# A change to a kernel

A Trainium2 kernel in raw Bass. Each change is traced through the code before it is run; then its result is given, and at the end why.

## The inputs

From the reference program:

~~~python
kernel_name = 'mk_pixart_seq_d1_seqx_r2_87c654'
~~~

The reference program's inputs, by name, type and shape:

~~~text
x: float32 [16, 224, 512]
cond_1024: float32 [16, 512]
ctx_1024: float32 [16, 750, 512]
L0_xcond_W_mod: float32 [512, 3072]
L0_xcond_b_mod: float32 [3072]
L0_xcond_W_qkv: float32 [512, 1536]
L0_xcond_b_qkv: float32 [1536]
L0_xcond_W_proj: float32 [512, 512]
L0_xcond_b_proj: float32 [512]
L0_xcond_W_qc: float32 [512, 512]
L0_xcond_b_qc: float32 [512]
L0_xcond_W_kvc: float32 [512, 1024]
L0_xcond_b_kvc: float32 [1024]
L0_xcond_W_cproj: float32 [512, 512]
L0_xcond_b_cproj: float32 [512]
L0_xcond_W_mlp1: float32 [512, 2048]
L0_xcond_b_mlp1: float32 [2048]
L0_xcond_W_mlp2: float32 [2048, 512]
L0_xcond_b_mlp2: float32 [512]
~~~

## The kernel

This version passes the check below. Parts that the changes do not touch are left out, as marked.

~~~python
from contextlib import ExitStack
import concourse.bass as bass
from concourse import mybir
ALU = mybir.AluOpType
ACT = mybir.ActivationFunctionType
F32 = mybir.dt.float32
F32R = mybir.dt.float32r
AX_X = mybir.AxisListType.X
P = 128
B, N, H = 16, 224, 512
S = 750
NH, HD = 16, 32
# ... lines 13 to 16 left out
ST, SN = 6, S // 6
# ... lines 18 to 22 left out
GT = 4
# ... lines 24 to 54 left out
    def sem(name):
        sems.append(nc.alloc_semaphore(f"{phase}_{name}"))
        return sems[-1]
# ... lines 58 to 64 left out
        self.nc, self.phase, self.at, self.end = nc, phase, at, end
# ... lines 66 to 69 left out
        at, self.at = self.at, self.at + (4 * words + 31) // 32 * 32
# ... lines 71 to 100 left out
def self_phase(nc, x, cond_t, w_mod, b_mod, w_qkv, b_qkv_t, w_proj, b_proj, w_qc, b_qc_t, gates, x1, qc, mod_t,
               context, w_kvc, b_kvc_t, wqkv, wqkv_raw, wkv, wkv_raw, c_in, seam, ident, neg_half, eps):
    with ExitStack() as ctx:
        sb, ps, sem = alloc(nc, ctx, "self")
# ... lines 105 to 176 left out
        xT_ps, xT_v, xT_h, xT_l = sem("xT_ps"), sem("xT_v"), sem("xT_h"), sem("xT_l")
# ... lines 178 to 216 left out
        FILL = [[("c", 1, 1), ("k", 0, 0)], [("k", 0, 1)], [("k", 1, 0)], [("k", 1, 1)],
# ... lines 218 to 233 left out
        INVERSE_AT, MEAN_AT = (6, NH + 5), (7, NH + 7)
# ... lines 235 to 244 left out
        def early_division(step):
            return step >= -2 and step != 2
# ... lines 247 to 426 left out
        def _(pe):
# ... lines 428 to 437 left out
            def channels(kind, o, c, m, w, first_chunk, src, done, halves=None):
                at = (first_chunk + m) * P
                for k in range(KC):
                    if halves is not None and k % 2 == 0:
                        pe.wait_ge(xT_l, halves.n(2, k // 2 + 1))
# ... lines 443 to 660 left out
        def _(dve):
            def stats(b, src, ready, value, st, mv, s_stats, s_mv):
# ... lines 663 to 668 left out
                for t in range(QT):
                    last = dve.bn_aggr(mv[:, t], st[:, t])
                last.then_inc(s_mv, 1)
            def neg_mean(b, mv, rs, nm, s_rstd, s_nmr):
                dve.wait_ge(s_rstd, b.n(1, 1))
                dve.scalar_tensor_tensor(out=nm[:], in0=mv[:, :, 0], scalar=-1.0, in1=rs[:], op0=ALU.mult, op1=ALU.mult).then_inc(s_nmr, 1)
            def modulate(b, c):
                bank = FIRST_TX[c] if b.c == 0 else tx_ps
                if c == 0:
                    wait(dve, xT_l, b.n(2, 0))
                dve.wait_ge(xT_ps, b.n(2, c + 1))
                for k in range(2):
                    m = 2 * c + k
                    last = dve.tensor_scalar(xv[:, m], bank[:, k * N:(k + 1) * N], mod_t[:, KC + m, b.c:b.c + 1],
                                             mod_t[:, m, b.c:b.c + 1], ALU.mult, ALU.add)
# ... lines 684 to 718 left out
            def neg_mean_context(o):
                dve.wait_ge(rstd_c, o + 1)
                dve.scalar_tensor_tensor(out=nm_c[:], in0=mv_c[:, :, 0], scalar=-1.0, in1=rs_c[:], op0=ALU.mult, op1=ALU.mult).then_inc(nmr_c, 1)
# ... lines 722 to 747 left out
            def normalize(b, g):
# ... lines 749 to 753 left out
                dve.tensor_tensor(ou[:], or_ps[:, 0:N], rb[:], ALU.mult).then_inc(o_done, 1)
# ... lines 755 to 763 left out
            def body(b, att, nxt, prv, old):
                z, y2, far_b = b.plus(-1), b.plus(-2), b.plus(2)
                for h in range(NH):
# ... lines 767 to 813 left out
                    for o in range(2):
# ... lines 815 to 818 left out
                        if seam_step(b, h) == MEAN_AT[o]:
                            neg_mean_context(o)
            def low_w(i):
                raw, high, low, factor = CHUNKS[i]
                dve.wait_ge(w_h, i + 1)
                dve.scalar_tensor_tensor(out=low, in0=raw, scalar=factor, in1=high.bitcast(F32), op0=ALU.mult,
# ... lines 825 to 856 left out
            dve.tensor_tensor(silu[:], cond[:], cond_i[:], ALU.mult).then_inc(silu_done, 1)
# ... lines 858 to 868 left out
            for c in range(2):
                at = slice(2 * c, 2 * c + 2)
                dve.wait_ge(xT_h, c + 1)
                dve.wait_ge(xT_v, c + 1)
                dve.tensor_tensor(xT[1][:, at], xv[:, at], xT[0][:, at].bitcast(F32), ALU.subtract).then_inc(xT_l, 1)
            dve.wait_ge(columns_in, 32)
            dve.tensor_scalar(bqs[:], bqkv[:, 0:KC], SCALE, None, ALU.mult)
            dve.tensor_scalar(bqcs[:], bqc[:], SCALE, None, ALU.mult).then_inc(bias_scaled, 1)
# ... lines 877 to 907 left out
        def _(act):
            def apply_ln(b, t, src, dst, rs, nm, s_nmr, s_out):
                act.wait_ge(s_nmr, b.n(1, 1))
                act.activation(dst[:, t], src[:, t], ACT.Identity, bias=nm[:, t:t + 1], scale=rs[:, t:t + 1]).then_inc(s_out, 1)
# ... lines 912 to 915 left out
            def normalize_context(o, t):
                act.wait_ge(nmr_c, o + 1)
                act.activation(c_in[:, t], c_in[:, t], ACT.Identity, bias=nm_c[:, t:t + 1], scale=rs_c[:, t:t + 1]).then_inc(chat_c, 1)
# ... lines 919 to 937 left out
            def high_k(i):
# ... lines 939 to 943 left out
                act.activation(seam.nat[0][:, g, c0:c0 + cn], k_bank(i)[:, 0:cn], ACT.Identity, bias=seam.bkv[:, g:g + 1]).then_inc(seam.k_h, 1)
            def high_x(b, c):
                act.wait_ge(xT_v, b.n(2, c + 1))
                wait(act, v_ps, b.n(2, 0))
                act.copy(xT[0][:, 2 * c:2 * c + 2], xv[:, 2 * c:2 * c + 2]).then_inc(xT_h, 1)
            def highs(b, c, ready, high, bias, first_chunk, dst):
                act.wait_ge(ready, b.n(2, c + 1))
                for m in range(2):
                    last = act.activation(dst[0][:, 2 * c + m], pj_ps[c][:, m * N:(m + 1) * N], ACT.Identity,
# ... lines 953 to 964 left out
            def high_o(b, g):
# ... lines 966 to 968 left out
                act.activation(oT[0][:, g], ou[:], ACT.Identity, bias=bqkv[:, 2 * KC + g:2 * KC + g + 1]).then_inc(oT_h, 1)
# ... lines 970 to 1036 left out
            def high_w(i):
                raw, high, _, factor = CHUNKS[i]
                act.wait_ge(w_in[i], 16)
                act.activation(high, raw, ACT.Identity, scale=factor).then_inc(w_h, 1)
            a = Batch(0)
            act.wait_ge(cond_in, 16)
            act.activation(cond_e[:], cond[:], ACT.Exp, scale=-1.0).then_inc(exp_done, 1)
# ... lines 1044 to 1071 left out
        def _(pool):
            def rstd(b, mv, ve, rs, s_mv, s_ve, s_rstd):
                pool.wait_ge(s_mv, b.n(1, 1))
                pool.tensor_tensor(ve[:], mv[:, :, 1], eps[0:QN, 0:QT], ALU.add).then_inc(s_ve, 1)
                pool.wait_ge(s_ve, b.n(1, 1))
                pool.tensor_tensor(rs[:], ve[:], neg_half[0:QN, 0:QT], ALU.pow).then_inc(s_rstd, 1)
            def low_x(b, c):
                at = slice(2 * c, 2 * c + 2)
                pool.wait_ge(xT_h, b.n(2, c + 1))
                pool.tensor_tensor(xT[1][:, at], xv[:, at], xT[0][:, at].bitcast(F32), ALU.subtract).then_inc(xT_l, 1)
                pool.wait_ge(xT_l, b.n(2, c + 1))
# ... lines 1083 to 1088 left out
            def residual(b, t):
# ... lines 1090 to 1094 left out
                pool.tensor_tensor(y[:, t], y[:, t], gate[:], ALU.mult).then_inc(gated, 1)
# ... lines 1096 to 1106 left out
            def body(b, att, nxt, prv, old):
                a, z, y2, far_b = b.plus(1), b.plus(-1), b.plus(-2), b.plus(2)
                for h in range(NH):
# ... lines 1110 to 1112 left out
                    if h == 0 and old:
                        after_sums(b, h if b.c == B - 1 else -1)
                        rstd(y2, mv2, ve2, rs2, mvs2, vareps2, rstd2)
# ... lines 1116 to 1118 left out
                        low_x(far_b, 1)
                    for o, l in late(b, h, att, prv) if h > 0 or b.c != B - 1 else ():
                        sum_p(o, l)
                    if h == 14 and far(b):
                        after_sums(b, h)
                        low_x(far_b, 0)
                    if seam_step(b, h) in INVERSE_AT:
                        after_sums(b, h)
                        inverse_std_context(INVERSE_AT.index(seam_step(b, h)))
                    if h == 7 and far(b):
                        after_sums(b, h)
                        rstd(far_b, mv1, ve1, rs1, mvs1, vareps1, rstd1)
                        pool.wait_ge(rstd1, far_b.n(1, 1))
                    if b.c == B and h == 9:
                        pool.wait_ge(sum_ps, KC * B)
                        set_ones(pool, [seam.kst[0][:, j] for j in range(HPG)], seam.ones_set, 0)
                    if h in (12, 13) and prv:
                        after_sums(b, h)
                        residual(z, h - 12)
                        pool.wait_ge(summed, z.n(2, h - 11))
                    if b.c == B and h == 13:
                        rstd(z, mv2, ve2, rs2, mvs2, vareps2, rstd2)
                        pool.wait_ge(rstd2, z.n(1, 1))
            pool.memset(ident[:], 0.0)
            pool.memset(neg_half[:], -0.5)
            pool.memset(eps[:], EPS).then_inc(filled, 1)
            pool.memset(ones[:], 1.0).then_inc(constant, 1)
            pool.wait_ge(filled, 1)
            pool.affine_select(out=ident[:], in_=ident[:], compare_op=ALU.not_equal, fill=1.0, base=0,
                               pattern=[[-1, P]], channel_multiplier=1).then_inc(shaped, 1)
            pool.wait_ge(shaped, 1)
            pool.wait_ge(constant, 1)
            a = Batch(0)
            pool.memset(kst[TERMS * HD:ROWS, 1].bitcast(F32), 1.0).then_inc(odd_ones, 1)
            pool.wait_ge(odd_ones, 1)
            rstd(a, mv1, ve1, rs1, mvs1, vareps1, rstd1)
            pool.wait_ge(rstd1, 1)
            rstd(a.plus(1), mv1, ve1, rs1, mvs1, vareps1, rstd1)
            pool.wait_ge(rstd1, 2)
            for c in range(2):
                low_x(a.plus(1), c)
            bodies(body)
            pool.wait_ge(proj_ps, 2 * B)
            set_ones(pool, [seam.kst[1][:, j] for j in range(HPG)], seam.ones_set, 1)
EARLY_PIECES = 12
BANKS = ("sc0", "sc1", "sc2", "even", "tr0", "tr1", "odd", "or")
def both(ahead, behind):
    def program(eng):
        ahead(eng)
        behind(eng)
    return program
class First:
    def __init__(self, nc, sem, seam, low_at, wcp, mod_t, banks, pieces, x1, b_vc_t, b_cproj, b_mlp1_t):
        self.wcp, self.mod_t, self.b_vc_t, self.b_mlp1_t = wcp, mod_t, b_vc_t, b_mlp1_t
        self.x1 = x1.rearrange("b t n -> (b t) n")
        self.b_cproj = b_cproj.rearrange("(a n) -> a n", a=1).broadcast_to([P, H])
        at = seam.nat_at[0] + 4 * MLP
        self.high_end = at + 8 * KC * GN
        room = Room(nc, "mlp", at, self.high_end)
        low = room.take("xT_l", [P, KC, GN], F32R)
        self.o_raw = nc.alloc_sbuf_tensor_at("mlp_o_raw", [P, KC, GN], F32, offset=room.at)
        high = room.take("xT_h", [P, KC, GN], F32R)
        self.xT, self.oT = (high, low), (low, high)
        room = Room(nc, "mlp", seam.x_at + 4 * MLP + 4 * MLP // P * H, seam.kst_at)
        self.x2 = room.take("x2", [P, 2 * GT, H])
        self.x2_end = room.at
        rest = nc.alloc_sbuf_tensor_at("mlp_xv_first", [P, KC - 1, GN], F32, offset=low_at)
        self.xv = [room.take("xv_first0", [P, GN])[:]] + [rest[:, k] for k in range(KC - 1)]
        room = Room(nc, "mlp", low_at + 4 * MLP // P * H, seam.x_at)
        self.bcp, self.b1 = room.take("bcp", [P, H]), room.take("b1", [P, MLP // P])
        room = Room(nc, "mlp", seam.nat_at[0] - 320, seam.nat_at[0])
        self.st, self.mv = room.take("st", [P, GT, 6]), room.take("mv", [P, GT, 2])
        self.ve, self.rs, self.nm = (room.take(s, [P, GT]) for s in ("ve", "rs", "nm"))
        self.bv, self.turn, self.gelu_first = room.take("bv", [P, KC]), room.take("turn", [1, 1]), room.take("gelu_first", [1, 1])
        self.turned = (banks[0], banks[1], banks[2], banks[6])
        self.w_in = [sem(f"w_in{i}") for i in range(pieces)]
        self.w_h, self.w1_l, self.sum_ps, self.o_done = (sem(s) for s in ("w_h", "w1_l", "sum_ps", "o_done"))
        self.o_out = [sem(f"o_out{i}") for i in range(2)]
        self.bv_in, self.bcp_in, self.b1_in = sem("bv_in"), sem("bcp_in"), sem("b1_in")
        self.first_o, self.first_x = [sem(f"first_o{g}") for g in range(KC)], [sem(f"first_x{t}") for t in range(GT)]
        self.oT_h, self.oT_l, self.cp_ps, self.x_biased, self.x2_done = (sem(s) for s in ("oT_h", "oT_l", "cp_ps", "x_biased", "x2_done"))
        self.stats_done, self.mvs, self.vareps, self.rstd = (sem(s) for s in ("stats_done", "mvs", "vareps", "rstd"))
        self.nmr, self.xhat, self.xT_ps, self.xv_done = (sem(s) for s in ("nmr", "xhat", "xT_ps", "xv_done"))
        self.xT_h, self.xT_l = sem("xT_h"), sem("xT_l")
        self.pv_done, self.inverted = sem("pv_done"), sem("inverted")
def segments(u):
    found, at = [], u * P
    while at < (u + 1) * P:
        end = min((at // N + 1) * N, (u + 1) * P)
        found.append((at - u * P, end - u * P, at // N))
        at = end
    return found
def cross_phase(nc, ctx_in_dram, qc, o_dram, wkv, c_in, seam, pieces, ident, neg_half, eps, sems, banks, lead):
    sem = lambda name: sems(f"cross_{name}")
    ROWS = TERMS * HD + 2
    bkv, cT, nat = seam.bkv, seam.cT, seam.nat
    middle = Room(nc, "cross", seam.x_at + 4 * KC * S, seam.free_at)
    prT = middle.take("prT", [SN, HPG + 1, ST, N])
    prT_last = nc.alloc_sbuf_tensor_at("cross_prT_last", [SN, HPG - 1, ST, N], F32, offset=seam.low.at)
    kst = [[k[:, j] for j in range(HPG)] for k in (*seam.kst, seam.low.take("kst2", [ROWS, HPG, S], F32R))]
    psum = seam.low.take("psum", [SN, HPG + 1, N])
    qst = [*seam.qst, *(seam.low.take(f"qst{g}", [ROWS, HPG, N], F32R) for g in (2, 3))]
    fourth = [seam.room.take(f"kst3{j}", [ROWS, S], F32R) for j in range(3)]
    spare = Room(nc, "cross", seam.kst_at + 4 * KC * S, seam.nat_at[0])
    fourth.append(spare.take("kst33", [ROWS, S], F32R))
    kst.append([k[:] for k in fourth])
    rb = spare.take("rb", [P, N])
    small = Room(nc, "cross", lead.high_end, seam.nat_at[1])
    ou = small.take("ou", [P, 2, N])
    part = small.take("part", [SN, 2, N])
    mrow = [spare.take("mrow_h", [HPG * QT, QN], F32R), seam.low.take("mrow_l", [HPG * QT, QN], F32R)]
    parts = small.take("parts", [QN, 2, HPG, QT, 2])
    nmax = small.take("nmax", [QN, 2, HPG * QT])
    turn = small.take("turn", [1, 1])
    top = Room(nc, "cross", seam.qst_end, SBUF_END)
    vt = [seam.vt, top.take("vt1", [SN, ST, H])]
    ones = top.take("ones", [SN, HD])
    st, mv = top.take("st", [SN, ST, 6]), top.take("mv", [SN, ST, 2])
    ve, rs, nm = top.take("ve", [SN, ST]), top.take("rs", [SN, ST]), top.take("nm", [SN, ST])
    lead.ones, lead.rb, lead.ou = ones, rb, ou[:, 1]
    lead.last = [prT[:, HPG], *(prT_last[:, j] for j in range(HPG - 1))]
    *sc_ps, even_ps, tr0_ps, tr1_ps, odd_ps, or_ps = banks
    tr_ps = (tr0_ps, tr1_ps)
    R0 = 256
    w_in = lead.w_in
    w_h, w_l, w1_l = lead.w_h, sem("w_l"), lead.w1_l
    c_loaded = [sem(f"c_loaded{t}") for t in range(ST)]
    stats_done, mvs, vareps, rstd, nmr, chat = (sem(s) for s in ("stats_done", "mvs", "vareps", "rstd", "nmr", "chat"))
    cT_ps, cT_h, cT_l = seam.cT_ps, seam.cT_h, seam.cT_l
    k_ps, k_h, k_l = seam.k_ps, seam.k_h, seam.k_l
    v_ps, v_done = seam.v_ps, seam.v_done
    k_stacked = seam.k_stacked + [sem(f"k_stacked{g}") for g in range(2, KC)]
    q_stacked = seam.q_stacked + [sem(f"q_stacked{g}") for g in range(2, KC)]
    k_last = sem("k_last")
    scored = [sem(f"scored{u}") for u in range(3)]
    maxed, m_least, m_ps, m_h, m_row, m_in = (sem(s) for s in ("maxed", "m_least", "m_ps", "m_h", "m_row", "m_in"))
    st_ps, exped, pre_summed, p_summed, constant = (sem(s) for s in ("st_ps", "exped", "pre_summed", "p_summed", "constant"))
    rest_h, rest_l = sem("rest_h"), sem("rest_l")
    pv_done, inverted = lead.pv_done, lead.inverted
    sum_ps, o_done, o_out = lead.sum_ps, lead.o_done, lead.o_out
    STACK, QSTACK = 16 * HPG * TERMS, 16 * TERMS
    UNITS = (((0, 0, SHALF[0], 0),), ((1, 0, SHALF[0], 0),), ((0, SHALF[0], SHALF[1], 0), (1, SHALF[0], SHALF[1], SHALF[1])))
    FILL = [[("k", 0, 0)], [("k", 0, 1)], [("k", 1, 0)], [("k", 1, 1)], [("k", 2, 0)], [("k", 2, 1)], [], [("v", 0)],
            [("k", 3, 0)], [("v", 1)], [("k", 3, 1), ("c", 0), ("c", 1)], [("v", 2), ("c", 2)], [("v", 3)], [("v", 4), ("c", 3)],
            [("c", 4)], [("v", 5), ("c", 5)]]
    PV_EARLY, TILE_EARLY = (6, 14), (("c", 0), ("c", 4))
    ORDER = [f for step in FILL for f in step]
    LAG = 6
    def last_step(b, h):
        return (b.c - (B - 1)) * NH + h
    CPROJ_AT = {11: 0, 12: 1, 13: 2, 14: 3}
    HIGH_O_AT, LOW_O_AT = {8: (2,), 9: (3,), 10: (0, 1)}, {8: (2,), 9: (3,), 10: (0, 1)}
    O_ORDER = (2, 3, 0, 1)
# ... lines 1272 to 1278 stand in the diff
    def bodies(eng, body):
        for c in range(B + 1):
            body(Batch(c), c < B, c < B - 1, c > 0)
    def far(b):
        return not (isinstance(b.i, int) and b.c > B - 3)
    def exists(b, kind):
        at = 2 if not isinstance(b.i, int) else b.c
        return {"k": at < B - 1, "v": at < B - 1, "c": at < B - 2}[kind]
    OF = {"k": 1, "v": 1, "c": 2}
    def fill_at(b, h, kinds):
        return [(f, b) for f in FILL[h] if f[0] in kinds and exists(b, f[0])]
    def evicted(b, fill):
        kind, *where = fill
        o = b.plus(OF[kind])
        if kind == "k":
            return k_l, o.n(2 * KC, 2 * where[0] + where[1] + 1)
        return {"v": v_done, "c": cT_l}[kind], o.n(ST, where[0] + 1)
    TURN_BANK = (0, 1, 1, 1)
    STATS_AT = (1, 2, 4, 6, 7, 9)
    def latest(b, parity, count):
        mine = [(b.plus(-1), f) for f in ORDER[parity::2] if b.c > 0 and exists(b.plus(-1), f[0])]
        mine += [(b, f) for f in ORDER[:count][parity::2] if exists(b, f[0])]
        return evicted(*mine[-1]) if mine else (v_done, ST)
    def bank_free(b, fill):
        i = ORDER.index(fill)
        return latest(b, i % 2, i)
    def turns_before(fill):
        step = [h for h in range(NH) if fill in FILL[h]][0]
        return (step + 1) // HPG if fill[0] == "c" else step // HPG
    def turn_bank(b, g):
        return (even_ps, odd_ps)[0 if b.c == B - 1 and g == KC - 1 else TURN_BANK[g]]
    def turn_bank_free(b, g):
        if b.c == B - 1 and g == KC - 1:
            return lead.x2_done, 3
        step = HPG * g + HPG - 1
        return latest(b, TURN_BANK[g], sum(len(FILL[h]) for h in range(step)) + len([f for f in FILL[step] if f[0] != "c"]))
    def place(b, fill):
        return (even_ps, odd_ps)[ORDER.index(fill) % 2]
    def here(b):
        return b.plus(-2)
    def bank(h, c):
        return tr_ps[(h + c) % 2]
    def late(b, h, att, prv):
        if h >= LAG:
            return [(b, h - LAG)] if att else []
        return [(b.plus(-1), h - LAG + NH)] if prv else []
    def whole(b, h):
        return KC * b.c + h // HPG >= KC * (B - 2) + 2
    def slot(h):
        return HPG if h % (2 * HPG) == HPG else h % HPG
    def late_group(b, h, att, prv):
        if h % HPG != (LAG + HPG) % HPG:
            return []
        g = (h - LAG - HPG) // HPG
        if g >= 0:
            return [(b, g)] if att else []
        return [(b.plus(-1), g + KC)] if prv else []
    def divided(b, h, att, prv, lag):
        found = []
        for back in (lag - 1, lag):
            step = last_step(b, h - back)
            if (step < NH and ((h - back) % NH not in PV_EARLY or step >= 0)) == (back == lag - 1):
                found += late_group(b, h - back, att, prv)
        return found
    def last_slot(b, h):
        return b.c == B - 1 and h > NH - HPG
    def probabilities(b, h):
        return prT_last[:, h - (NH - HPG) - 1] if last_slot(b, h) else prT[:, slot(h)]
    MID_PARTS, END_PARTS = {}, {}
    for at, c, g in ((2, B - 2, 2), (6, B - 2, 3), (10, B - 1, 0), (14, B - 1, 1)):
        MID_PARTS[at], END_PARTS[at] = (c, g, range(0, ST)), (c, g, range(ST, 2 * ST))
    MID_PARTS[18], END_PARTS[18] = (B - 1, 2, range(0, 3)), (B - 1, 2, range(3, 6))
    MID_PARTS[19], MID_PARTS[20] = (B - 1, 2, range(6, 9)), (B - 1, 2, range(9, 12))
    END_PARTS[21] = (B - 1, 3, range(0, ST))
    def out_bank(b, g):
        return even_ps if b.c == B - 1 and g == 2 else or_ps
    def sync(sp):
        def load_c(b, t):
            wait(sp, cT_ps, b.n(ST, t + 1 - ST))
            load_tiles(sp, c_in, ctx_in_dram[b.c], t, t + 1, c_loaded[t])
# ... lines 1359 to 1429 left out
    def tensor(pe):
# ... lines 1431 to 1553 left out
        def body(b, att, nxt, prv):
            a = b.plus(1)
            for h in range(NH):
                step = last_step(b, h)
                cproj_due, steady = CPROJ_AT.get(step), step < 0
# ... lines 1559 to 1578 left out
                if step in MID_PARTS:
                    product_parts(*MID_PARTS[step])
                if h % HPG == HPG - 1 and att:
                    turn_maxima(b, h // HPG)
                for o, l in late(b, h, att, prv):
                    score_t(o, l, 2)
                for u in (1, 2):
                    if h < NH - 1 and att:
                        score(b, h + 1, u)
                    if h == NH - 1 and nxt:
                        score(a, 0, u)
                for f, o in fill_at(b, h, "c") if h not in PV_EARLY else ():
                    if f in TILE_EARLY:
                        fill_(o, f)
                for o, g in late_group(b, h, att, prv) if h not in PV_EARLY and steady else ():
                    pv(o, g)
                    sums(o, g)
                for o, g in late_group(b, h - 1, att, prv) if h - 1 in PV_EARLY and steady else ():
                    sums(o, g)
                if step in END_PARTS:
                    product_parts(*END_PARTS[step])
                for f, o in fill_at(b, h, "c") if h not in PV_EARLY else ():
                    if f not in TILE_EARLY:
                        fill_(o, f)
                for t in TURN_X_AT.get(last_step(b, h), ()):
                    first_trans(t)
        for u in range(3):
            score(Batch(0), 0, u)
        bodies(pe, body)
    def vector(dve):
        def stats(b, t):
            if b.c == 2:
                dve.wait_ge(seam.c_loaded[t // 3], 96)
            else:
                dve.wait_ge(c_loaded[t], here(b).n(32, 0))
            dve.bn_stats(st[:, t], c_in[:, t]).then_inc(stats_done, 1)
        def aggregate(b, half):
            at = range(3 * half, 3 * half + 3)
            dve.wait_ge(stats_done, here(b).n(ST, 3 * half + 3))
            dve.memset(turn[:], 0.0)
            for t in at:
                last = dve.bn_aggr(mv[:, t], st[:, t])
            last.then_inc(mvs, 1)
        def neg_mean(b, half):
            dve.wait_ge(rstd, here(b).n(2, half + 1))
            at = slice(3 * half, 3 * half + 3)
            dve.scalar_tensor_tensor(out=nm[:, at], in0=mv[:, at, 0], scalar=-1.0, in1=rs[:, at], op0=ALU.mult, op1=ALU.mult).then_inc(nmr, 1)
        def low(b, fill):
            kind, *where = fill
            at_b, b = b, b.plus(OF[kind])
            if kind == "c":
                t, = where
                dve.wait_ge(cT_h, b.n(ST, t + 1))
                at = slice(t * SN, (t + 1) * SN)
                dve.tensor_tensor(cT[1][:, :, at], place(at_b, fill)[:, 0:KC * SN].rearrange("p (k n) -> p k n", k=KC),
                                  cT[0][:, :, at].bitcast(F32), ALU.subtract).then_inc(cT_l, 1)
            if kind == "k":
                g, half = where
                c0, cn = KHALVES[half]
                dve.wait_ge(k_h, b.n(2 * KC, 2 * g + half + 1))
                dve.scalar_tensor_tensor(out=nat[1][:, g, c0:c0 + cn], in0=place(at_b, fill)[:, 0:cn], scalar=bkv[:, g:g + 1],
                                         in1=nat[0][:, g, c0:c0 + cn].bitcast(F32), op0=ALU.add, op1=ALU.subtract).then_inc(k_l, 1)
        def row_max(b, h, u):
            g, j = h // HPG, h % HPG
            dve.wait_ge(scored[u], b.n(NH, h + 1))
            if u < QT:
                dve.tensor_reduce(parts[:, g % 2, j, u, 0:1], sc_ps[u][0:QN, 0:SHALF[0]], AX_X, ALU.max, negate=True).then_inc(maxed, 1)
            else:
                dve.tensor_reduce(parts[:, g % 2, j, :, 1], sc_ps[u][0:QN, 0:QT * SHALF[1]].rearrange("p (t k) -> p t k", t=QT), AX_X, ALU.max,
                                  negate=True).then_inc(maxed, 1)
        def first_low_o(g):
            dve.wait_ge(lead.oT_h, O_ORDER.index(g) + 1)
            dve.scalar_tensor_tensor(out=lead.oT[1][:, g], in0=lead.o_raw[:, g], scalar=lead.bv[:, g:g + 1],
                                     in1=lead.oT[0][:, g].bitcast(F32), op0=ALU.add, op1=ALU.subtract).then_inc(lead.oT_l, 1)
        def first_residual(t):
            dve.wait_ge(lead.cp_ps, t + 1)
            dve.wait_ge(lead.x_biased, t + 1)
            dve.tensor_tensor(lead.x2[:, t], (even_ps, odd_ps)[t % 2][:], lead.x2[:, t], ALU.add).then_inc(lead.x2_done, 1)
            dve.wait_ge(lead.x2_done, t + 1)
            dve.bn_stats(lead.st[:, t], lead.x2[:, t]).then_inc(lead.stats_done, 1)
# ... lines 1659 to 1668 stand in the diff
                for r0, r1, b in segments(t):
                    last = dve.tensor_scalar(lead.xv[k][:, t * P + r0:t * P + r1], lead.turned[t][:, k * P + r0:k * P + r1],
                                             lead.mod_t[:, KC + k, b:b + 1], lead.mod_t[:, k, b:b + 1], ALU.mult, ALU.add)
            last.then_inc(lead.xv_done, 1)
        def first_low_x():
            for k in range(KC):
                dve.wait_ge(lead.xT_h, k + 1)
                dve.tensor_tensor(lead.xT[1][:, k], lead.xv[k], lead.xT[0][:, k].bitcast(F32), ALU.subtract).then_inc(lead.xT_l, 1)
        def least(b, g):
            dve.wait_ge(maxed, b.n(NH * 3, 3 * HPG * (g + 1)))
            wait(dve, m_ps, b.n(KC, g - 1))
            dve.tensor_reduce(nmax[:, g % 2], parts[:, g % 2].rearrange("p j t u -> p (j t) u"), AX_X, ALU.min).then_inc(m_least, 1)
        def split_maxima(b, g):
            turned = turn_bank(b, g)[0:HPG * QT, 0:QN]
            dve.wait_ge(m_ps, b.n(KC, g + 1))
            wait(dve, m_in, b.n(32 * KC, 32 * g))
            dve.tensor_copy(mrow[0][:], turned).then_inc(m_h, 1)
            dve.wait_ge(m_h, b.n(KC, g + 1))
            dve.tensor_tensor(mrow[1][:], turned, mrow[0][:].bitcast(F32), ALU.subtract).then_inc(m_row, 1)
        def invert(b, g):
            dve.wait_ge(sum_ps, b.n(KC, g + 1))
            wait(dve, o_done, b.n(KC, g))
            dve.reciprocal(rb[:], out_bank(b, g)[:, R0:R0 + N]).then_inc(inverted, 1)
        def normalize(b, g):
            dve.wait_ge(pv_done, b.n(KC, g + 1))
            wait(dve, o_out[g % 2], b.n(32, 16 * (g // 2)))
            dve.wait_ge(inverted, b.n(KC, g + 1))
            dve.tensor_tensor(ou[:, g % 2], out_bank(b, g)[:, 0:N], rb[:], ALU.mult).then_inc(o_done, 1)
        def body(b, att, nxt, prv):
# ... lines 1698 to 1705 stand in the diff
                    if h == NH - 1 and nxt:
                        row_max(a, 0, u)
                    if u == 0 and h % HPG == HPG - 1 and att:
                        split_maxima(b, h // HPG)
                    for o, g in divided(b, h, att, prv, 3) if u == 0 and step < 25 else ():
                        normalize(o, g)
                    if u == 0 and step in RESIDUAL_AT:
                        first_residual(RESIDUAL_AT[step])
                    for f, o in fill_at(b, h, "c") if u == 0 and h in PV_EARLY else ():
                        low(o, f)
                if h % HPG == HPG - 2 and att:
                    least(b, h // HPG)
                for f, o in fill_at(b, h, "kv"):
                    low(o, f)
                for f, o in fill_at(b, h, "c") if h not in PV_EARLY else ():
                    low(o, f)
                for o, g in divided(b, h, att, prv, 2) if step < 24 else ():
                    invert(o, g)
                for g in LOW_O_AT.get(step, ()):
                    first_low_o(g)
                if step in MODULATE_AT:
                    first_modulate(MODULATE_AT[step])
                if step == SPLIT_X_AT:
                    first_low_x()
                if far(b) and h in STATS_AT:
                    stats(b.plus(2), STATS_AT.index(h))
                if far(b) and h in (4, 9):
                    aggregate(b.plus(2), h // 6)
                if far(b) and h in (6, 10):
                    neg_mean(b.plus(2), h // 10)
        dve.memset(ones[:], 1.0).then_inc(constant, 1)
        for u in range(3):
            row_max(Batch(0), 0, u)
        dve.wait_ge(rest_h, 1)
        for m in range(2):
            last = dve.scalar_tensor_tensor(out=seam.natq[1][:, 2 + m], in0=tr1_ps[:, m * N:(m + 1) * N], scalar=seam.bqcs[:, 2 + m:3 + m],
                                            in1=seam.natq[0][:, 2 + m].bitcast(F32), op0=ALU.add, op1=ALU.subtract)
        last.then_inc(rest_l, 1)
        bodies(dve, body)
    def scalar(act):
        def apply_ln(b, t):
            if t % 3 == 0:
                act.wait_ge(nmr, here(b).n(2, t // 3 + 1))
            act.activation(c_in[:, t], c_in[:, t], ACT.Identity, bias=nm[:, t:t + 1], scale=rs[:, t:t + 1]).then_inc(chat, 1)
        def high(b, fill):
            kind, *where = fill
            at_b, b = b, b.plus(OF[kind])
            if kind == "c":
                t, = where
                act.wait_ge(cT_ps, b.n(ST, t + 1))
                wait(act, v_ps, b.n(ST, t + 1 - ST))
                wait(act, k_ps, b.n(2 * KC, 0 if t >= 4 else -1))
                act.copy(cT[0][:, :, t * SN:(t + 1) * SN], place(at_b, fill)[:, 0:KC * SN].rearrange("p (k n) -> p k n", k=KC)).then_inc(cT_h, 1)
            if kind == "k":
                g, half = where
                c0, cn = KHALVES[half]
                act.wait_ge(k_ps, b.n(2 * KC, 2 * g + half + 1))
                if half == 0:
                    wait(act, k_stacked[g], b.n(STACK, 0))
                act.activation(nat[0][:, g, c0:c0 + cn], place(at_b, fill)[:, 0:cn], ACT.Identity, bias=bkv[:, g:g + 1]).then_inc(k_h, 1)
            if kind == "v":
                t, = where
                act.wait_ge(v_ps, b.n(ST, t + 1))
                wait(act, pv_done, b.n(KC, -KC))
                act.copy(vt[b.par][:, t], place(at_b, fill)[0:SN, 0:H]).then_inc(v_done, 1)
        def high_piece(i):
            act.wait_ge(w_in[i], 16)
            act.copy(pieces[i][2], pieces[i][1]).then_inc(w_h, 1)
        def first_high_o(g):
            if g == O_ORDER[0]:
                act.wait_ge(lead.bv_in, 16)
            if g == 0:
                act.wait_ge(k_stacked[2], STACK * B)
                act.wait_ge(k_stacked[3], STACK * B - STACK // 2)
                act.wait_ge(k_last, STACK // 2)
# ... lines 1781 to 1787 stand in the diff
            act.wait_ge(lead.xv_done, GT)
            act.wait_ge(lead.cp_ps, GT)
            for k in range(KC):
                act.copy(lead.xT[0][:, k], lead.xv[k]).then_inc(lead.xT_h, 1)
        def exps(b, h, c):
            act.wait_ge(st_ps, b.n(3 * NH, 3 * h + c + 1))
            if b.c == 0 and h == 0 and c == 0:
                act.wait_ge(seam.x1_out, 32 * B)
            if c == 0 and not last_slot(b, h):
                g, j = h // HPG, h % HPG
                read = g if j else g - 1
                if whole(b, (read - 1) * HPG):
                    act.wait_ge(sum_ps, b.n(KC, read))
                else:
                    wait(act, p_summed, b.n(NH, h - (HPG if j else 2 * HPG) + 1))
                    wait(act, pv_done, b.n(KC, read))
            act.activation(probabilities(b, h)[:, 2 * c:2 * c + 2], bank(h, c)[0:SN, 0:2 * N].rearrange("p (k t) -> p k t", k=2),
                           ACT.Exp).then_inc(exped, 1)
        def body(b, att, nxt, prv):
            for h in range(NH):
                for c in range(ST // 2):
                    for f, o in fill_at(b, h, "kv") if c == 2 and h + 1 not in PV_EARLY else ():
                        high(o, f)
                    for f, o in fill_at(b, h, "c") if c == 1 and h in PV_EARLY else ():
                        high(o, f)
                    for o, l in late(b, h, att, prv):
                        exps(o, l, c)
                for f, o in fill_at(b, h, "kv") if h + 1 in PV_EARLY else ():
                    high(o, f)
                for f, o in fill_at(b, h, "c") if h not in PV_EARLY else ():
                    high(o, f)
                step = last_step(b, h)
                for i in HIGH_AT.get(step, ()):
                    high_piece(i)
                for g in HIGH_O_AT.get(step, ()):
                    first_high_o(g)
                if step in NORM_AT:
                    first_ln(NORM_AT[step])
                if step == SPLIT_X_AT:
                    first_high_x()
                    act.activation(lead.gelu_first[:], eps[0:1, 0:1], ACT.Gelu_apprx_tanh)
                if far(b) and 8 <= h < 8 + ST:
                    apply_ln(b.plus(2), h - 8)
        for m in range(2):
            last = act.activation(seam.natq[0][:, 2 + m], tr1_ps[:, m * N:(m + 1) * N], ACT.Identity, bias=seam.bqcs[:, 2 + m:3 + m])
        last.then_inc(rest_h, 1)
        bodies(act, body)
    def gpsimd(pool):
        def inverse_std(b, half):
            at = slice(3 * half, 3 * half + 3)
            pool.wait_ge(mvs, here(b).n(2, half + 1))
            pool.tensor_tensor(ve[:, at], mv[:, at, 1], eps[0:SN, 0:3], ALU.add).then_inc(vareps, 1)
            pool.wait_ge(vareps, here(b).n(2, half + 1))
            pool.tensor_tensor(rs[:, at], ve[:, at], neg_half[0:SN, 0:3], ALU.pow).then_inc(rstd, 1)
        def low_piece(i):
            pool.wait_ge(w_h, i + 1)
            pool.tensor_tensor(pieces[i][3], pieces[i][1], pieces[i][2].bitcast(F32), ALU.subtract).then_inc(w_l if i < KC else w1_l, 1)
        def first_bias_x(t):
            if t == 0:
                pool.wait_ge(lead.bcp_in, 16)
            pool.wait_ge(lead.first_x[t], 16)
            pool.tensor_tensor(lead.x2[:, t], lead.x2[:, t], lead.bcp[:], ALU.add).then_inc(lead.x_biased, 1)
        def first_inverse_std(t):
            pool.wait_ge(lead.mvs, t + 1)
            pool.tensor_tensor(lead.ve[:, t:t + 1], lead.mv[:, t, 1:2], eps[:, 0:1], ALU.add).then_inc(lead.vareps, 1)
            pool.wait_ge(lead.vareps, t + 1)
            pool.tensor_tensor(lead.rs[:, t:t + 1], lead.ve[:, t:t + 1], neg_half[:, 0:1], ALU.pow).then_inc(lead.rstd, 1)
        def store(b, g):
            pool.wait_ge(o_done, b.n(KC, g + 1))
            pool.dma_start(o_dram[g * P:(g + 1) * P, bass.ds(b.index(), 1)].rearrange("p a t -> p (a t)"), ou[:, g % 2]).then_inc(o_out[g % 2], 16)
        def stack_last_k(heads):
            pool.wait_ge(k_l, 2 * KC * B)
            pool.wait_ge(st_ps, 3 * NH * (B - 1))
            for j in heads:
                for r, s in enumerate((0, 1, 0)):
                    pool.dma_start(kst[3][j][HD * r:HD * r + HD].bitcast(F32),
                                   nat[s][HD * j:HD * j + HD, 3].bitcast(F32)).then_inc(k_last, 16)
        def sum_p(b, h):
            g, j = h // HPG, slot(h)
            pool.wait_ge(exped, b.n(3 * NH, 3 * h + 3))
# ... lines 1868 to 1874 left out
        def body(b, att, nxt, prv):
            for h in range(NH):
# ... lines 1877 to 1883 left out
                step = last_step(b, h)
                if step == 5:
                    stack_last_k(range(2, HPG))
                for t in BIAS_X_AT.get(step, ()):
                    first_bias_x(t)
                for i in LOW_AT.get(step, ()):
                    low_piece(i)
                if step in INVERSE_AT:
                    first_inverse_std(INVERSE_AT[step])
# ... lines 1893 to 1897 left out
def mlp_phase(nc, x1, o_dram, pieces, w1, b_mlp1_t, w_mlp2, b_mlp2, seam, low_at, gates, out, ident, neg_half, eps, sems, banks, lead):
# ... lines 1899 to 1902 left out
    sem = lambda name: sems(f"mlp_{name}")
# ... lines 1904 to 1907 left out
    at = middle.at
# ... lines 1909 to 1914 left out
    st, mv, ve, rs, nm, mod_t, wcp = lead.st, lead.mv, lead.ve, lead.rs, lead.nm, lead.mod_t, lead.wcp
# ... lines 1916 to 1929 left out
    stats_done, mvs, vareps, rstd, nmr, xhat = lead.stats_done, lead.mvs, lead.vareps, lead.rstd, lead.nmr, lead.xhat
    xT_ps, xv_done, xT_h, xT_l = lead.xT_ps, lead.xv_done, lead.xT_h, lead.xT_l
# ... lines 1932 to 1948 left out
    RESIDUAL_AT = {5: 0, 8: 1, 10: 2, 12: 3}
    NORM_AT = {6: 0, 9: 1, 11: 2, 13: 3}
# ... lines 1951 to 1957 left out
        at = EARLY_PIECES + LATE_PIECES[c] if n == 0 and c in LATE_PIECES else len(pieces)
# ... lines 1959 to 2017 left out
    def tensor(pe):
# ... lines 2019 to 2032 left out
        def hidden(q):
# ... lines 2034 to 2037 left out
            for k in range(KC):
                if c == 0:
                    pe.wait_ge(xT_l, KC * n + k + 1)
# ... lines 2041 to 2070 left out
        for n in range(GROUPS):
            for c in range(MC):
# ... lines 2073 to 2076 left out
                due_turn, due_residual = ahead(n, c, TURN_AT), ahead(n, c, RESIDUAL_AT)
# ... lines 2078 to 2088 left out
    def vector(dve):
# ... lines 2090 to 2092 left out
        def statistics(u):
# ... lines 2094 to 2098 left out
            dve.bn_aggr(mv[:, t], st[:, t]).then_inc(mvs, 1)
        def neg_mean(u):
            t = u % GT
            dve.wait_ge(rstd, u + 1)
            dve.scalar_tensor_tensor(out=nm[:, t:t + 1], in0=mv[:, t, 0:1], scalar=-1.0, in1=rs[:, t:t + 1], op0=ALU.mult,
                                     op1=ALU.mult).then_inc(nmr, 1)
# ... lines 2105 to 2118 left out
        def modulate(u):
# ... lines 2120 to 2122 left out
            for k in range(KC):
                for r0, r1, b in segments(u):
                    last = dve.tensor_scalar(xv[:, k, t * P + r0:t * P + r1], t_ps[:, k * P + r0:k * P + r1],
                                             mod_t[:, KC + k, b:b + 1], mod_t[:, k, b:b + 1], ALU.mult, ALU.add)
            last.then_inc(xv_done, 1)
        def low_x(n):
            for k in range(KC):
                dve.wait_ge(xT_h, KC * n + k + 1)
                dve.tensor_tensor(xT[1][:, k], xv[:, k], xT[0][:, k].bitcast(F32), ALU.subtract).then_inc(xT_l, 1)
# ... lines 2132 to 2140 left out
        def last_division():
# ... lines 2142 to 2145 left out
            dve.tensor_tensor(lead.ou, t_ps[:, 0:N], lead.rb[:], ALU.mult).then_inc(o_done, 1)
# ... lines 2147 to 2153 left out
        def last_result(t):
# ... lines 2155 to 2158 left out
            dve.tensor_tensor(y(t), a_ps[t][:], last_gate_rows(t), ALU.mult).then_inc(a_gated, 1)
            dve.wait_ge(a_gated, t + 1)
            dve.tensor_tensor(y(t), y(t), tile(n, t), ALU.add).then_inc(last_summed, 1)
        for n in range(GROUPS):
            for c in range(MC):
# ... lines 2164 to 2173 left out
                due_turn, due_split, due_residual = ahead(n, c, TURN_AT), ahead(n, c, SPLIT_AT), ahead(n, c, RESIDUAL_AT)
# ... lines 2175 to 2182 left out
    def scalar(act):
# ... lines 2184 to 2191 left out
        def high_o(u):
            act.wait_ge(o_loaded, 16 * (u + 1 - GT))
            wait(act, cp_ps, u)
            for g in range(KC):
                last = act.activation(oT[0][:, g], o_in[:, g], ACT.Identity, bias=bv[:, g:g + 1])
            last.then_inc(oT_h, 1)
        def apply_ln(u):
            n, t = u // GT, u % GT
            act.wait_ge(nmr, u + 1)
            act.activation(x_in[:], tile(n, t), ACT.Identity, bias=nm[:, t:t + 1], scale=rs[:, t:t + 1]).then_inc(xhat, 1)
        def high_x(n):
# ... lines 2203 to 2205 left out
            for k in range(KC):
                act.copy(xT[0][:, k], xv[:, k]).then_inc(xT_h, 1)
# ... lines 2208 to 2213 left out
        act.wait_ge(xT_l, KC)
        for n in range(GROUPS):
            for c in range(MC):
# ... lines 2217 to 2223 left out
                due_norm, due_split = ahead(n, c, NORM_AT), ahead(n, c, SPLIT_AT)
# ... lines 2225 to 2228 left out
    def gpsimd(pool):
# ... lines 2230 to 2235 left out
        def inverse_std(u):
            t = u % GT
            pool.wait_ge(mvs, u + 1)
            wait(pool, xhat, u + 1 - GT)
            pool.tensor_tensor(ve[:, t:t + 1], mv[:, t, 1:2], eps[:, 0:1], ALU.add).then_inc(vareps, 1)
            pool.wait_ge(vareps, u + 1)
            pool.tensor_tensor(rs[:, t:t + 1], ve[:, t:t + 1], neg_half[:, 0:1], ALU.pow).then_inc(rstd, 1)
        def finish(n):
            for t in range(GT):
# ... lines 2245 to 2247 left out
                pool.tensor_tensor(y(t), y(t), gate[:, u % 2], ALU.mult).then_inc(gated, 1)
                pool.wait_ge(gated, u + 1)
                pool.tensor_tensor(y(t), y(t), tile(n, t), ALU.add).then_inc(summed, 1)
        def prepare_last(t):
# ... lines 2252 to 2254 left out
            pool.tensor_tensor(y(t), b2[:], last_gate_rows(t), ALU.mult).then_inc(b2_gated, 1)
            pool.wait_ge(b2_gated, t + 1)
            pool.tensor_tensor(tile(n, t), tile(n, t), y(t), ALU.add).then_inc(x_prepared, 1)
        for n in range(GROUPS):
            for c in range(MC):
# ... lines 2260 to 2263 left out
                u = ahead(n, c, RESIDUAL_AT)
# ... lines 2265 to 2278 left out
        sb, ps, sem = alloc(nc, ctx, "shared")
# ... lines 2280 to 2344 left out
~~~

## The check

Each version is built for the chip and then run in the instruction-level simulator with its race detector on. The run must end, and the outputs must be finite and agree with the reference within bounds. A version can fail by a data race, a semaphore race, a deadlock, NaN or inf, wrong values, a read of memory that it has not written, or a refusal by the build. The simulator fills memory that was never written with NaN and refuses most reads of bytes that still belong to an earlier tile. The race detector takes semaphore waits and drains, with what follows from them, as order. Queue order serves between TensorE's matmuls and transposes, except in the row-tile case below; on another engine it does not order a compute instruction's write after an earlier compute instruction's read, whatever the distance. It also counts as data races, when nothing orders them, two engines on one PSUM bank and 32-partition quadrant, reads included; two matmuls from different row tiles of one tiling mode into one bank and quadrant; and two Pool instructions in which different Q7 cores both read or both write the same 16 partitions, the cores being counted from each operand's start partition. A wait on an engine's compute instruction covers its earlier compute instructions. Most reads of SBUF or PSUM bytes last written under another tensor's name are refused, padding included.

## Change 1, to the kernel above

~~~diff
--- before.py
+++ after.py
@@ -1272,7 +1272,7 @@
     HIGH_AT = {6: (0, 1), 7: (2, 3), 11: (4, 5), 12: (6, 7), 13: (8, 9), 14: (10, 11)}
     LOW_AT = {7: (0, 1), 8: (2, 3), 12: (4, 5), 13: (6, 7), 14: (8, 9), 15: (10, 11)}
     BIAS_X_AT = {11: (0, 1), 12: (2, 3)}
-    RESIDUAL_AT, INVERSE_AT, MEAN_AT, NORM_AT = ({at + t: t for t in range(GT)} for at in (12, 12, 13, 13))
+    RESIDUAL_AT, INVERSE_AT, NORM_AT = ({at + t: t for t in range(GT)} for at in (12, 12, 13))
     TURN_X_AT = {NH - 1: (0, 1), NH: (2,), NH + 1: (3,)}
     MODULATE_AT = {NH + t: t for t in range(GT)}
     SPLIT_X_AT = NH + 5
@@ -1659,10 +1659,6 @@
             dve.wait_ge(lead.stats_done, t + 1)
             dve.memset(lead.turn[:], 0.0)
             dve.bn_aggr(lead.mv[:, t], lead.st[:, t]).then_inc(lead.mvs, 1)
-        def first_neg_mean(t):
-            dve.wait_ge(lead.rstd, t + 1)
-            dve.scalar_tensor_tensor(out=lead.nm[:, t:t + 1], in0=lead.mv[:, t, 0:1], scalar=-1.0, in1=lead.rs[:, t:t + 1],
-                                     op0=ALU.mult, op1=ALU.mult).then_inc(lead.nmr, 1)
         def first_modulate(t):
             dve.wait_ge(lead.xT_ps, t + 1)
             for k in range(KC):
@@ -1698,8 +1694,6 @@
             a = b.plus(1)
             for h in range(NH):
                 step = last_step(b, h)
-                if step in MEAN_AT:
-                    first_neg_mean(MEAN_AT[step])
                 for u in range(3):
                     if h < NH - 1 and att:
                         row_max(b, h + 1, u)
@@ -1781,7 +1775,13 @@
             act.wait_ge(lead.first_o[g], 16)
             act.activation(lead.oT[0][:, g], lead.o_raw[:, g], ACT.Identity, bias=lead.bv[:, g:g + 1]).then_inc(lead.oT_h, 1)
         def first_ln(t):
-            act.wait_ge(lead.nmr, t + 1)
+            nm = lead.nm[:, t:t + 1]
+            act.wait_ge(lead.mvs, t + 1)
+            act.activation(nm, lead.mv[:, t, 0:1], ACT.Identity, scale=-1.0).then_inc(lead.nmr, 1)
+            act.wait_ge(lead.rstd, t + 1)
+            act.wait_ge(lead.nmr, 2 * t + 1)
+            act.activation(nm, nm, ACT.Identity, scale=lead.rs[:, t:t + 1]).then_inc(lead.nmr, 1)
+            act.wait_ge(lead.nmr, 2 * t + 2)
             act.activation(lead.x2[:, GT + t], lead.x2[:, t], ACT.Identity, bias=lead.nm[:, t:t + 1],
                            scale=lead.rs[:, t:t + 1]).then_inc(lead.xhat, 1)
         def first_high_x():
~~~

### Trace

1. Hunks in order.
 - Hunk 1 drops `MEAN_AT` from the cross-phase table. `RESIDUAL_AT`, `INVERSE_AT` and `NORM_AT` stay at 12, 12 and 13.
 - Hunk 2 removes `first_neg_mean(t)` from the vector engine: a wait on `lead.rstd`, a write of `lead.nm[:, t]`, and one increment of `lead.nmr`.
 - Hunk 3 removes its call at steps 13 to 16.
 - Hunk 4 rewrites `first_ln(t)` on ScalarE. It waits on `lead.mvs`, writes `nm` with `scale=-1.0`, waits on `lead.rstd` and `lead.nmr`, rescales `nm` in place, then waits on `lead.nmr` again. Each `t` now makes two increments of `lead.nmr`.

2. Are the new operands legal? `lead.mv[:, t, 0:1]` and `nm` are `[P, 1]` fp32 in SBUF, and `scale=lead.rs[:, t:t + 1]` is a `[P, 1]` pointer operand. The Trainium skill's ScalarE page gives out = func(scale * in + bias), with scale as an immediate or a per-partition pointer, so both activations are well formed. A call without bias and with `scale=-1.0` also stands in `act.activation(cond_e[:], cond[:], ACT.Exp, scale=-1.0)`. The value is (-mean)*rs, the same product as the removed instruction. Nothing is wrong here.

3. Who writes the bytes that are read? `lead.mv[:, t]` comes from `dve.bn_aggr(lead.mv[:, t], lead.st[:, t]).then_inc(lead.mvs, 1)`, and ScalarE waits `lead.mvs` at t+1. `lead.rs[:, t]` comes from Pool's pow with `.then_inc(lead.rstd, 1)`, and ScalarE waits `lead.rstd` at t+1. Both are covered before use.

4. Is the same-engine chain on `nm` ordered? For t=0 the first activation takes `nmr` to 1 and `act.wait_ge(lead.nmr, 1)` precedes the rescale. The rescale takes it to 2, and the wait for 2 precedes the read as bias. For t=1 the values are 3 and 4, and for t=3 they are 7 and 8. The formulas 2t+1 and 2t+2 match, and ScalarE is the only incrementer in this phase. The chain closes.

5. Does the new waiting form a cycle? At step 13 ScalarE runs `first_ln(0)`. The vector engine makes `mvs` 1 in `first_residual(0)` at step 12, and Pool makes `rstd` 1 in `first_inverse_std(0)` at step 12. Neither of those waits on `nmr` or on `xhat` of the same tile. For t=3 they stand at step 15 and ScalarE at step 16. The vector engine now waits less than before. No cycle appears in the printed lines.

6. What went with the removed block? The vector engine's wait on `lead.rstd` is gone, which ordered it after Pool's read of `lead.mv`. Later it overwrites `mv` slot 0 in the MLP phase (`dve.bn_aggr(mv[:, t], st[:, t])`, u=4). Before that stands `first_modulate(t)`, with `dve.wait_ge(lead.xT_ps, t + 1)`. The transposes that raise `xT_ps` take what `xhat` announces (their lines are left out). `xhat` follows ScalarE's waits on `rstd` and its reads of `mv`. This ordering appears to survive.

7. Who else uses `lead.nmr`? `mlp_phase` takes it over: `stats_done, mvs, vareps, rstd, nmr, xhat = lead.stats_done, ...`. The count therefore carries on from the cross phase.
 - Producer: `neg_mean(u)` has `dve.wait_ge(rstd, u + 1)`, then writes `nm[:, t:t + 1]` and ends `.then_inc(nmr, 1)`.
 - Consumer: `apply_ln(u)` has `act.wait_ge(nmr, u + 1)`, then reads `tile(n, t)`, `nm[:, t:t + 1]` and `rs[:, t:t + 1]`.
 - The index u continues past the first group: `n, t = u // GT, u % GT`, and `wait(pool, xhat, u + 1 - GT)` fits u starting at 4. With 16*224 = 3584 rows and 128 per tile, u runs to 27.

8. Do the counts agree? In the earlier version four increments in the cross phase left `nmr` at 4, `neg_mean(4)` made it 5, and `apply_ln(4)` waited for 5. Now the cross phase leaves it at 8.
 - u=4: the wait for 5 was met by ScalarE's own first activation of t=2, before the MLP phase. It gives no order after `neg_mean(4)`.
 - u=7: the wait for 8 was met by the last rescale of t=3. Again it orders nothing on the vector engine.
 - u=8: `neg_mean(4)` makes 9, and `apply_ln(8)` waits for 9. It is released by the value of four tiles earlier.
 - u=27: `neg_mean(27)` makes 32 and `apply_ln(27)` waits for 28, which `neg_mean(23)` supplies.
 Every MLP normalization is four producer instructions too early.

9. Could another wait restore the order? `apply_ln` is printed in full and has only the `nmr` wait. Pool's `rs[:, t]` and the residual tile were ordered to ScalarE through the same chain `mvs` → `rstd` → `nmr`. ScalarE does not wait on `rstd` or `mvs` there. The surrounding loop lines are left out. The visible ScalarE waits, such as those in `high_o` and before the loop `act.wait_ge(xT_l, KC)`, concern other work and do not need `neg_mean(u)`. `NORM_AT = {6: 0, ...}` is only one column after `RESIDUAL_AT = {5: 0, ...}`, so the engines are meant to meet closely, with `nmr` as the join. So the vector engine's write of `nm[:, 0]` for u=4 and ScalarE's read of it have no order between them, and likewise Pool's write of `rs[:, 0]`.

10. Is it a semaphore race instead? `neg_mean(4)` follows `rstd` 5, hence Pool's `xhat` ≥ 1, and the vector engine's own path through `first_modulate(3)` needs `xT_ps` 4 after all of the first `xhat`. So ScalarE's eight increments precede the vector engine's ninth, and each count has one definite incrementer. The waits are met by one known increment each, only the wrong one.

11. Is it a hang? Thresholds are too low, never too high, so nothing stops. Stale `nm`, `rs` or tile values would also give wrong numbers, but the race detector meets the unordered accesses first.

12. Weighing: the cross-phase rewrite is sound by itself. The surplus of four on the shared `nmr` strips `apply_ln(4)` and all later ones of their order against the writers of `nm` and `rs`. That holds on every schedule unless an unseen line orders it. The forecast is a data race, with wrong values as the distant second.

Verdict before the run: it fails with a data race (chance of passing: 3 in 100).

### Result

The version failed with a data race.

~~~text
RaceCondition: Single-core race (core 0)
READ(mlp_x2_14165) without proper synchronization with prior op WRITE(mlp_x2_14165) which is DVE instruction #2776, but this READ is only synchronized with DVE instructions through #2773.
Prior Instruction I-33429 : DVE TensorTensor wait:S[late_x_biased]>=5 out=[dt.float32@mlp_x2_14165_set+2048:[[4096, 128], [1, 512]]] in=[dt.float32@late_odd_ps_set:[[512, 128], [1, 512]], dt.float32@mlp_x_in_14215_set:[[512, 128], [1, 512]]] op=AluOpType.add  update:S[late_x2_done]++1
Current Instruction I-37839 : ACT Activation wait:S[late_nmr]>=5 out=[dt.float32@mlp_x_in_14215_set:[[512, 128], [1, 512]]] in=[dt.float32@mlp_x2_14165_set+2048:[[4096, 128], [1, 512]], dt.float32@mlp_nm_14174_set:[[4, 128], [1, 1]], dt.float32@mlp_rs_14173_set:[[4, 128], [1, 1]], 0] func=ActivationFunctionType.Identity  update:S[late_xhat]++1
~~~

## Trying a fix

Steps 7 to 9 found this. I-37839 is `apply_ln(4)`, waiting for `late_nmr` 5, which the t=2 negation supplies. Its read of `mlp_x2` slot 4 races with DVE's add, #2776. The MLP threshold must count the four surplus increments. Shifting the one printed consumer needs no new semaphore.

~~~diff
--- before.py
+++ after.py
@@ -2198,5 +2198,5 @@
         def apply_ln(u):
             n, t = u // GT, u % GT
-            act.wait_ge(nmr, u + 1)
+            act.wait_ge(nmr, u + 1 + GT)
             act.activation(x_in[:], tile(n, t), ACT.Identity, bias=nm[:, t:t + 1], scale=rs[:, t:t + 1]).then_inc(xhat, 1)
         def high_x(n):
~~~

The cross phase ends at 8, so `neg_mean(4)` makes 9 and `apply_ln(4)` now waits for 9; for u=27 both are 32. That wait again covers `x2`, `nm` and `rs` through `x2_done`, `mvs` and `rstd`. No threshold exceeds its producer's count. The remaining risk is a left-out wait on `nmr`, or a fault in the ScalarE chain that the race hid; both seem small. Chance of passing: 91 in 100.

The patched version passed the check.

The run confirms that raising the wait in `apply_ln` by `GT` removes the reported race and exposes no other fault; the patched version was not run on a chip. The patch cures the fault: the wait for 9 at u=4 needs `neg_mean(4)`. The change stays whole. The MLP threshold now relies on two increments per tile in `first_ln`, where before it relied on one from `first_neg_mean`. The printed lines show no other wait on `nmr` in the MLP phase; that none stands in the left-out lines rests on the pass alone.

## Why change 1 failed

The deciding rule comes from the code's counts: a wait joins an engine only if that engine's increment, or the increment of an engine that had already waited for it, directly or through a chain, is needed to reach its threshold. Before the change, one increment per tile from `first_neg_mean` kept `nmr` level with u, so each wait in `apply_ln` needed its own `neg_mean(u)`.

A chip could be harmed too: the Trainium skill's overview says engines run in parallel and synchronize only through semaphores, so ScalarE could normalize an unfinished tile with old `nm` and `rs`. Not run.

The trace in hindsight. The forecast was right. Step 8 decided it, with 8 in place of 4 and the wait for 5 met early; step 7 found the shared semaphore.

Step 8's "four producer instructions too early" holds when counted in increments of `nmr`: each wait is met at count u+1, and `neg_mean(u)` makes u+5. For u=4 to 7 the increments that meet the waits are ScalarE's own, so there no `neg_mean` is waited for at all.

Step 9 named `nm` and `rs` as the racing pair. The message reports the race on the residual tile, which step 9 mentioned only as riding on the same chain. It reports no race on `nm` or `rs`; they likely raced as well.

Steps 6 and 9 leaned on left-out lines. The failing run settles step 9's doubt about another wait: none covered the vector engine's add. The patched version's pass bears out step 12, that the cross-phase rewrite is sound by itself.

To carry over. When a change adds increments to a semaphore that a later phase keeps counting, recompute that phase's first wait from the new total. Then raise the later thresholds by the surplus, or give the added intermediate step its own semaphore.
